# A change to a kernel

A Trainium2 kernel in Tile. Each change is traced through the code before it is run; then its result is given, and at the end why.

## The inputs

The reference program's inputs, by name, type and shape:

~~~text
x: float32 [8, 256, 512]
fside_S2_0: float32 [256]
ctx_2048: float32 [8, 256, 512]
mask_BxSx4224_bf0: bool [8, 256, 1056]
L0_attn_Wq: float32 [512, 512]
L0_attn_Wk: float32 [128, 512]
L0_attn_Wv: float32 [128, 512]
L0_attn_Wo: float32 [512, 512]
L0_attn_lambda_q1: float32 [16]
L0_attn_lambda_k1: float32 [16]
L0_attn_lambda_q2: float32 [16]
L0_attn_lambda_k2: float32 [16]
L0_attn_ln_w: float32 [32]
L0_xattn_k: float32 [32, 512]
L0_ffn_gate_up_proj: float32 [8, 704, 512]
L0_ffn_down_proj: float32 [8, 512, 352]
L0_ffn_router_w: float32 [8, 512]
L1_attn_w_qkv: float32 [1536, 512]
L1_attn_w_o: float32 [512, 512]
L1_xattn_wq: float32 [512, 512]
L1_xattn_wk: float32 [512, 512]
L1_xattn_wv: float32 [512, 512]
L1_xattn_wo: float32 [512, 512]
L1_ffn_W_gate: float32 [16, 512]
L1_ffn_W_qkv: float32 [1536, 512]
~~~

## The kernel

This version passes the check below. Parts that the changes do not touch are left out, as marked.

~~~python
import math
from bisect import insort
from contextlib import ExitStack
import concourse.bass as bass
import concourse.tile as tile
from concourse import mybir
from concourse._compat import with_exitstack
from concourse.masks import make_identity
F32 = mybir.dt.float32
BF16 = mybir.dt.bfloat16
AF = mybir.ActivationFunctionType
ALU = mybir.AluOpType
AX = mybir.AxisListType
PSUM = bass.MemoryType.PSUM
P = 128
B, S, D = 8, 256, 512
NT = B * S // P
TPG = 4
NG = NT // TPG
GT = TPG * P
KB = D // P
# ... lines 22 to 27 left out
NH = S // NHEAD
# ... lines 29 to 31 left out
NB = 2 * B * S // P + E - 1
NS = 2 * B * S // P + E // 2
ROWS = B * S + P
# ... lines 35 to 37 left out
def decoder_kernel(ctx: ExitStack, tc: tile.TileContext, a: dict, out: bass.AP):
# ... lines 39 to 43 left out
    small = ctx.enter_context(tc.tile_pool(name="small", bufs=4))
# ... lines 45 to 69 left out
    ctx_d = dram.tile([P, KB, B * S], F32, tag="ctx_d", name="ctx_d")
# ... lines 71 to 77 left out
    def toeplitz(h):
        flat = filters[h].rearrange("m c -> (m c)")[KPAD - D :]
        return flat.rearrange("(m c) -> m c", c=KPAD - 1)[:, :D]
    flip = [0]
    def evacuate(dst, src):
        flip[0] ^= 1
        if flip[0]:
            nc.scalar.copy(dst, src)
        else:
            nc.vector.tensor_copy(dst, src)
    def wait_for(ins, name, reason):
        tc.add_manual_dep(
            ins,
            name,
            mybir.DependencyInfo(mybir.DependencyClass.Sync, mybir.DependencyReason.DATA),
            reason=reason,
        )
    def load_w(slot, at, src, cols, behind=None):
        view = slot[:, at : at + KB * cols].rearrange("p (k c) -> p k c", k=KB)
        ins = nc.sync.dma_start(out=view, in_=src.rearrange("(k p) c -> p k c", p=P))
        if behind:
            wait_for(ins.ins, behind, "not among the tokens' transfers")
        return view
    def rsqrt(dst, src, scale):
        n = dst.shape[-1]
        nc.gpsimd.tensor_scalar(dst, src, scale, EPS, ALU.mult, ALU.add)
        nc.gpsimd.tensor_tensor(dst, dst, neg_half[:, :n], ALU.pow)
    def moments(mv, src):
        st = small.tile([P, 6], F32, tag="bn_st", name="bn_st")
        nc.vector.bn_stats(out=st, in_=src)
        nc.vector.bn_aggr(out=mv, in_=st)
    def norm_later(dst, src, later=lambda f: f()):
        mv = small.tile([P, 2], F32, tag="bn_mv", name="bn_mv")
        moments(mv, src)
        rstd = small.tile([P, 1], F32, tag="rstd", name="rstd")
        later(lambda: rsqrt(rstd, mv[:, 1:2], 1.0))
        return lambda: nc.vector.tensor_scalar(
            dst, src, mv[:, 0:1], rstd, ALU.subtract, ALU.mult
        )
    def layernorm(dst, src):
        norm_later(dst, src)()
    def transpose(psum, dst, src, tag="tr"):
        pt = psum.tile([P, KB, P], F32, tag=tag, name="pt")
        for k in range(KB):
            nc.tensor.transpose(pt[:, k, :], src[:, k * P : (k + 1) * P], ident)
        evacuate(dst, pt)
    def project(ps, lhsT, rhs, n=KB):
        for k in range(n):
            nc.tensor.matmul(ps, lhsT=lhsT(k), rhs=rhs(k), start=(k == 0), stop=(k == n - 1))
    def columns_by_block(ps, dst, w, n, rhs):
        for k in range(KB):
            nc.tensor.matmul(
                ps[32 * k : 32 * k + 32, :],
                lhsT=w[:, n * k : n * k + 32],
                rhs=rhs(k),
                start=True,
                stop=True,
            )
        nc.scalar.copy(dst, ps)
    def sum_of_blocks(dst, pt, parts):
        for i in range(pt.shape[1]):
            nc.tensor.transpose(pt[:, i, :], parts[:, i * P : (i + 1) * P], ident)
        n = dst.shape[2]
        nc.vector.tensor_reduce(
            dst, pt.rearrange("p t (k r n) -> p t r n k", k=KB, n=n)[:, :, 0], AX.X, ALU.add
        )
    MM, TR = 0.86, 0.45
    def product_steps(tile, lhsT, rhs, done, cost=MM):
        ps = []
        def step(k):
            if k == 0:
                ps.append(tile())
            nc.tensor.matmul(
                ps[0], lhsT=lhsT(k), rhs=rhs(k), start=(k == 0), stop=(k == KB - 1)
            )
            if k == KB - 1:
                done(ps[0])
        return [(cost, lambda k=k: step(k)) for k in range(KB)]
    def turned(pools, dst, src, tag="mm"):
        pt = pools.tile([P, KB, P], F32, tag=tag, name="pt")
# ... lines 158 to 163 stand in the diff
            if ti == 0:
                xT.append(work.tile([P, KB, GT], F32, tag="xT", name="xT", bufs=1))
            turned(pools, xT[0][:, :, ti * P : (ti + 1) * P], x[g * TPG + ti])
        return xT, [(0, [(TR, lambda ti=ti: step(ti))]) for ti in range(TPG)]
    def add_norm_later(work, t, ps, at):
        r = work.tile([P, D], F32, tag="row", name="res", bufs=3)
        nc.vector.tensor_tensor(r, ps, x[t], ALU.add)
        at(1, "mid", norm_later(x[t], r, lambda f: at(0, "end", f)))
    class Pipeline:
        def __init__(self):
            self.steps = []
        def push(self, *stages):
            self.steps.append(list(stages))
            for step in reversed(self.steps):
                step.pop(0)()
            self.steps = [step for step in self.steps if step]
        def flush(self):
            while self.steps:
                for step in reversed(self.steps):
                    step.pop(0)()
                self.steps = [step for step in self.steps if step]
    def diff_attention():
        st0 = ctx.enter_context(ExitStack())
        wpool = st0.enter_context(tc.tile_pool(name="w_diff", bufs=1))
        w = wpool.tile([P, 7168], F32, tag="w", name="w_l0")
        wk = load_w(w, 2048, a["L0_attn_Wk"], P)
        wq_in = load_w(w, 0, a["L0_attn_Wq"], D)
        load_x(range(2, TPG))
        wv = load_w(w, 2560, a["L0_attn_Wv"], P)
        wo = w[:, 3072:5120].rearrange("p (k c) -> p k c", k=KB)
        for t in range(4):
            nc.sync.dma_start(
                out=wo[32 * t : 32 * t + 32],
                in_=a["L0_attn_Wo"][P * t : P * (t + 1), :].rearrange("(k d) c -> d k c", d=32),
            )
        lnw = const.tile([P, 1], F32, tag="lnw", name="lnw")
        for i in range(4):
            nc.sync.dma_start(out=lnw[32 * i : 32 * (i + 1), :], in_=a["L0_attn_ln_w"].unsqueeze(1))
        lv = const.tile([P, 4, HD0], F32, tag="lv", name="lv")
        for i, n in enumerate(("q1", "k1", "q2", "k2")):
            nc.sync.dma_start(
                out=lv[:, i, :],
                in_=a[f"L0_attn_lambda_{n}"].unsqueeze(0).broadcast_to([P, HD0]),
            )
        load_x(range(TPG, NT))
        spread_filters()
        wq = w[:, 5120:7168].rearrange("p (k c) -> p k c", k=KB)
        for i in range(KB):
            dst = wq[:, :, i * P : (i + 1) * P].rearrange("p k (n d) -> p k n d", d=HD0)
            src = wq_in.rearrange("p k (n i d) -> p k i n d", i=4, d=HD0)[:, :, i]
            for k in range(KB):
                if i % 2:
                    nc.vector.tensor_copy(dst[:, k], src[:, k])
                else:
                    nc.gpsimd.tensor_copy(dst[:, k], src[:, k])
        half = const.tile([P, 2], F32, tag="half", name="half")
        for i in range(2):
            nc.vector.tensor_reduce(
                half[:, i : i + 1],
                ident.rearrange("p (s i d) -> p s i d", i=2, d=HD0)[:, :, i, :],
                AX.XY,
                ALU.add,
            )
        quad = const.tile([P, 4], F32, tag="quad", name="quad")
        nc.vector.tensor_reduce(quad, ident.rearrange("p (t d) -> p t d", t=4), AX.X, ALU.add)
        nc.vector.tensor_scalar(
            wo, wo, lnw, 1.0 - LAMBDA_INIT, ALU.mult, ALU.mult
        )
        lam = const.tile([P, 4], F32, tag="lam", name="lam")
        lp = const.tile([P, 2, HD0], F32, tag="lp", name="lp")
        for i in range(2):
            nc.vector.tensor_tensor(lp[:, i, :], lv[:, 2 * i, :], lv[:, 2 * i + 1, :], ALU.mult)
        nc.vector.tensor_reduce(lam[:, 0:2], lp, AX.X, ALU.add)
        nc.scalar.activation(lam[:, 0:2], lam[:, 0:2], AF.Exp)
        nc.vector.tensor_tensor(lam[:, 2:3], lam[:, 1:2], lam[:, 0:1], ALU.subtract)
        nlam = const.tile([P, 1], F32, tag="nlam", name="nlam")
        nc.vector.tensor_scalar(nlam, lam[:, 2:3], LAMBDA_INIT, None, ALU.subtract)
        clear_slots(wpool)
        def prepare(work, pools, g, at, here):
            qT = work.tile([P, KB, GT], F32, tag="qT", name="qT")
            kz = work.tile([P, 2, GT], F32, tag="kz", name="kz")
            v = work.tile([P, TPG, P], F32, tag="v", name="v", bufs=3)
            xT, turns = turned_group(work, pools, g)
            batches = [slice(b * S, (b + 1) * S) for b in range(2)]
            def values(ti, ps=[]):
                if ti == 0:
                    ps.append(pools.tile([P, TPG, P], F32, tag="mm", name="ps_v"))
                project(
                    ps[-1][:, ti, :],
                    lambda k: xT[0][:, k, ti * P : (ti + 1) * P],
                    lambda k: wv[:, k, :],
                )
                if ti == TPG - 1:
                    nc.scalar.copy(v, ps.pop())
            values_steps = [(MM, lambda ti=ti: values(ti)) for ti in range(TPG)]
            def keys(tokens):
                def done(ps):
                    for i in range(2):
                        nc.scalar.mul(kz[:, i, tokens], ps, half[:, i : i + 1])
                n = tokens.stop - tokens.start
                return product_steps(
                    lambda: pools.tile([P, n], F32, tag="mm", name="ps_k"),
                    lambda k: wk[:, k, :],
                    lambda k: xT[0][:, k, tokens],
# ... lines 268 to 270 left out
            if g:
                need = turns + [(0, values_steps), (0, keys(slice(0, GT)))]
            else:
                need = turns[:2] + [(0, keys(batches[0]))]
                need += [(3, steps) for _, steps in turns[2:]]
                need += [(8, keys(batches[1])), (9, values_steps)]
            for b, tokens in enumerate(batches):
                for c, first in enumerate((0, 1, 4, 5)):
                    block = feature_block(pools, qT, xT, wq, 0, c, HD0**-0.5, tokens)
                    need.append((8 * b + first, block))
            need.sort(key=lambda piece: piece[0])
            if g == NG - 1:
                for t in range(2):
                    load_context(work, t)
                for t in range(NT):
                    slot = 16 * g + 6 + t
                    at(slot - here, "fill", [(TR, lambda t=t: turn_context(work, pools, t))])
            return (
                need,
                lambda rows, c, at, n: qT[rows, c // 4 * 2 + c % 2, at : at + n],
                lambda rows, c, at, n: kz[rows, c // 2 % 2, at : at + n],
# ... lines 292 to 297 left out
        def turn_context(work, pools, t):
            c = work.tile([P, KB, P], F32, tag="cT", name="cT")
            turned(pools, c, cx.pop(t))
# ... lines 301 to 303 left out
        def gather(work, pools, at, yT, n, c, o, r):
# ... lines 305 to 309 left out
            d = work.tile([P, S], F32, tag="second", name="second")
# ... lines 311 to 315 left out
            def sums():
                ps = pools.tile([P, 2, 4], F32, tag="mm", name="ps_ss")
# ... lines 318 to 328 left out
                at(1, "fill", [(TR / 2, lambda: scale(wide))])
            def scale(wide):
                pt = pools.tile([P, 2, P], F32, tag="mm", name="pt_rr")
# ... lines 332 to 336 left out
                if k == 1:
                    last.extend(out_tile(work, pools, 2 * n + i, yT, at) for i in range(2))
                    for steps in last:
                        at(0, "fill", steps[: KB - 1])
                elif k == KB - 1:
                    for steps in last:
                        at(0, "fill", steps[KB - 1 :])
# ... lines 344 to 346 left out
        def squares(n):
            n = n % 2 * KB * S
            return w[:, n : n + KB * S].rearrange("p (k s) -> p k s", k=KB)
        def out_tile(work, pools, t, yT, at):
            return out_block(pools, yT, t % 2, wo, lambda ps: add_norm_later(work, t, ps, at))
        def finish(work, pools, t0, yT, at):
            cost = 2 * (0.4 + TR + KB * MM)
# ... lines 354 to 362 left out
            means = work.tile([P, S], F32, tag="means", name="means", bufs=1)
            def sums():
                ps = pools.tile([P, S], F32, tag="mm", name="ps_ss")
# ... lines 366 to 376 left out
                pt = pools.tile([P, 2, P], F32, tag="mm", name="pt_ss")
# ... lines 378 to 386 left out
            def roots(i, rr):
# ... lines 388 to 396 left out
                at(apart + 1, "fill", [(TR, lambda: scaled(i))])
            def scaled(i):
                pt = pools.tile([P, KB, P], F32, tag="mm", name="pt_rr")
# ... lines 400 to 413 left out
    def long_conv(router, load_experts, xh, ch, ps_t, meanwhile):
        skip = a["fside_S2_0"]
        with ExitStack() as st:
# ... lines 417 to 420 left out
            sk = work.tile([P, S], F32, tag="skip", name="skip", bufs=1)
            nc.sync.dma_start(out=sk, in_=skip.unsqueeze(0).broadcast_to([P, S]))
            tokens = ctx_d.rearrange("p k (b i s) -> p k b i s", b=B, i=2)
            for i in range(2):
                for k in range(KB):
                    nc.sync.dma_start(out=ch[i][:, k], in_=tokens[:, k, :, i, :])
# ... lines 427 to 500 left out
        at = pool.tile([P, m], F32, tag="fm_at", name="fm_at")
# ... lines 502 to 528 left out
    def experts(rt):
# ... lines 530 to 540 left out
        def load_gu_last(pieces):
            k = KB - 1
            gu[k] = [p[:, : E * FF].rearrange("p (e c) -> p e c", c=FF) for p in pieces]
# ... lines 544 to 553 left out
        before = rt.tile([P, P], F32, tag="before", name="before")
# ... lines 555 to 558 left out
        slots = rt.tile([P, 2, NT], mybir.dt.int32, tag="slots", name="slots")
# ... lines 560 to 574 left out
        def router(work, rows_late):
# ... lines 576 to 598 left out
            def route(ps_t, xv, half):
                tiles = list(range(half, NT, 2))
# ... lines 601 to 621 left out
                def logits():
                    pt = ps_t.tile([P, PH // 2, P], F32, tag="tr", name="pt_r")
                    i, rows = part.pop()
                    sum_of_blocks(raw[:, i : i + PH // 2, :], pt, rows)
                def token_tile(i, pool):
# ... lines 627 to 636 left out
                    xn.append(r)
# ... lines 638 to 642 left out
                    if (i + 1) % (PH // 2) == 0:
                        j = i + 1 - PH // 2
                        rows = pool.tile([P, D], F32, tag="rpart", name="rpart", bufs=1)
                        columns_by_block(
                            ps_t.tile([P, D], F32, tag="tr", name="ps_r"),
                            rows,
# ... lines 649 to 652 left out
                        part.append((j, rows))
# ... lines 654 to 676 left out
                def send():
# ... lines 678 to 690 left out
                    for i, t in enumerate(tiles):
                        for j in range(2):
# ... lines 693 to 703 left out
                            if half == 0:
                                sent.append(ins.ins.name)
# ... lines 706 to 717 left out
        def block_table(ps_t, counts, half):
# ... lines 719 to 725 left out
            for row, step in ((full, P), (blk, 1)):
                nc.gpsimd.iota(
                    row,
                    pattern=[[step, row.shape[-1]]],
# ... lines 730 to 800 left out
        def blocks(ps_t, buffers, late_tokens, meanwhile):
            with ExitStack() as st:
# ... lines 803 to 807 left out
                def load(b):
# ... lines 809 to 826 left out
                    if half == 0:
                        tc.declare_no_dep(
                            ins.ins,
                            group="dispatch1",
                            reason="all slots of these blocks are of tokens of the first half",
                        )
                        for name in sent:
                            wait_for(ins.ins, name, "the tokens of the first half")
# ... lines 835 to 838 left out
                for i, (f0, m) in enumerate(FCH):
# ... lines 840 to 844 left out
                    dn.append(d)
                xT = {}
                def turn(b):
                    xT[b] = work.tile([P, KB, P], F32, tag="xT", name="xT_b")
                    if b < NE:
                        turned(ps_t, xT[b], xb[b][2], "tr")
                    else:
                        transpose(ps_t, xT[b], xb[b][2])
                def gate_up(b, between=lambda: None):
                    e, row, _ = xb.pop(b)
                    x_b = xT.pop(b)
# ... lines 856 to 869 left out
                    behind.append((b, e, row, h))
                def turn_hidden():
# ... lines 872 to 880 left out
                    turned_h.append((b, e, row, hT))
                def down():
                    b, e, row, hT = turned_h.pop(0)
                    po = psum.tile([P, D], F32, tag="o", name="po_m")
                    for i, (_, m) in enumerate(FCH):
# ... lines 886 to 947 left out
                assert NB - NS <= len(buffers)
# ... lines 949 to 961 left out
        def combine(t, buffers):
# ... lines 963 to 965 left out
            def load():
                ins = nc.sync.dma_start(out=x[t], in_=xd[t])
                if t > 1:
                    wait_for(ins.ins, arrived[t - 2], "the rows of an earlier tile")
# ... lines 970 to 976 left out
                arrived.append(ins.ins.name)
            def add(later=lambda f: f()):
# ... lines 979 to 982 left out
                norm.append(norm_later(x[t], x[t], later))
            return load, add, lambda: norm[0]()
        return clear_slots, load_experts, load_gu_last, router, blocks, combine, wide
    def causal_attention(name, prepare, finish, upb=KB, gather=None):
# ... lines 987 to 992 left out
        with ExitStack() as st:
# ... lines 994 to 999 left out
            for i in range(2):
                neg.append(work.tile([P, 3, 4, upb], F32, tag=f"neg{i}", name="neg", bufs=1))
                n = work.tile([P, 2, 4, 32], BF16, tag=f"terms{i}", name="terms", bufs=1)
                nc.vector.memset(n, 0.0)
                terms.append(n)
# ... lines 1005 to 1012 left out
            def maxima(u):
                g, b, c = unit(u)
                q, k, _ = groups[g]
                ps = ps_sc.tile([P, 4, D], F32, tag="sc", name="ps_q")
                block = ps[:, :, : 3 * P].rearrange("p s (j k) -> p s j k", j=3)
                for j, (i, keys) in enumerate(((0, 0), (1, 1), (1, 0))):
                    for s in range(4):
                        rows = slice(32 * s, 32 * s + 32)
                        nc.tensor.matmul(
                            block[:, s, j, :],
                            lhsT=q(rows, c, b * S + i * P, P),
                            rhs=k(rows, c, b * S + keys * P, P),
# ... lines 1025 to 1027 left out
                d = work.tile([P, 3, 4, P], F32, tag="rows", name="rows", bufs=1 if name == "s" else 2)
                nc.scalar.copy(d.rearrange("p j s k -> p s j k"), block)
                rows = d[:, 0:2].rearrange("p j s k -> p (j s) k")
                nc.gpsimd.affine_select(
                    out=rows,
                    in_=rows,
# ... lines 1034 to 1053 left out
            def turn(n):
                ps = pools.tile([P, 2, P], F32, tag="mm", name="ps_n")
# ... lines 1056 to 1064 left out
                negT[n] = work.tile([P, S], BF16, tag="negT", name="negT")
                nc.scalar.copy(negT[n], ps.rearrange("p i c -> p (i c)"))
            def weights(u):
                g, b, c = unit(u)
                q, k, _ = groups[g]
                ps = ps_sc.tile([P, 4, D], F32, tag="sc", name="ps_k")
                block = ps[:, :, : 3 * P].rearrange("p s (j q) -> p s j q", j=3)
                for j in range(2):
                    at = 1 if j else slice(0, 3, 2)
                    for s in range(4):
                        rows = slice(32 * s, 32 * s + 32)
                        nc.tensor.matmul(
                            block[:, s, at, :],
                            lhsT=k(rows, c, b * S + j * P, P),
                            rhs=q(rows, c, b * S + j * P, P * (2 - j)),
# ... lines 1080 to 1082 left out
                    for s in range(4):
                        rows = slice(32 * s, 32 * s + 32)
                        nc.tensor.matmul(
                            block[:, s, at, :],
                            lhsT=take[rows, c : c + 1].broadcast_to([32, P]),
                            rhs=negT[u // upb][rows, j * P :],
# ... lines 1089 to 1094 left out
                    out=p[:, 0:2].rearrange("p j s q -> p (j s) q"),
                    in_=p[:, 0:2].rearrange("p j s q -> p (j s) q"),
                    compare_op=ALU.is_ge,
                    fill=0.0,
                    base=0,
                    pattern=[[0, 8], [1, P]],
                    channel_multiplier=-1,
                )
                if u < units - upb:
                    nc.gpsimd.tensor_tensor(p[:, 3], p[:, 1], p[:, 2], ALU.add)
            def products(u):
                g, b, c = unit(u)
                v = groups[g][2]
                p = pT.pop(u)
                late = u >= units - upb
                spare = late and u % 2
                ps = (pools if spare else ps_pv).tile(
                    [P, 2, S], F32, tag="mm" if spare else "pv", name="ps_pv"
                )
                for j in range(2):
                    for s in range(4):
                        nc.tensor.matmul(
                            ps[32 * s : 32 * s + 32, 0, j * P :],
                            lhsT=v(2 * b + j, 4 * c + s),
                            rhs=p[:, 1, s, :] if j else p[:, 0:3:2, s, :],
                            start=(j == 0),
                            stop=(j == 1),
                        )
                first = p[:, 0:3:2] if late else p[:, 0:4:3]
                for j in range(2 if late else 1):
                    for s in range(4):
                        nc.tensor.matmul(
                            ps[32 * s : 32 * s + 32, 1, j * P :],
                            lhsT=ones_v,
                            rhs=p[:, 1, s, :] if j else first[:, :, s, :],
                            start=(j == 0),
                            stop=(j == 1 or not late),
                        )
                r = work.tile([P, S], F32, tag="rsum", name="rsum")
                nc.vector.reciprocal(r, ps[:, 1, :])
                if c == 0:
                    yT[u // upb] = work.tile([P, KB, S], F32, tag="yT", name="yT_b")
                if gather:
                    gather(work, pools, at, yT[u // upb], u // upb, c, ps[:, 0, :], r)
                else:
                    nc.vector.tensor_tensor(yT[u // upb][:, c, :], ps[:, 0, :], r, ALU.mult)
            upg = 2 * upb
            units = upg * NG
            wait = upb + 1
            lag = wait + 1
            now = [0]
            events = {}
            queue, after, current = [], [], []
            due = [0]
            def at(slots, place, f):
                if place == "due mid":
                    at(slots, "mid", lambda: insort(queue, f, key=lambda piece: piece[0]))
                elif place == "fill":
                    after.append((now[0] + slots, f))
                    after.sort(key=lambda piece: piece[0])
                else:
                    events.setdefault((now[0] + slots, place), []).append(f)
            def happen(place):
                for f in events.pop((now[0], place), []):
                    f()
            def fill(budget):
                while budget > 0.3:
                    if not current:
                        if after and after[0][0] <= now[0]:
                            due[0] = units + 99
                            current.extend(after.pop(0)[1])
                        elif queue:
                            due[0], steps = queue.pop(0)
                            current.extend(steps)
                        else:
                            return 0.0
                    c, f = current.pop(0)
                    f()
                    budget -= c
                return budget
# ... lines 1175 to 1181 stand in the diff
                    while current:
                        c, f = current.pop(0)
                        f()
                        spent += c
                    if queue and queue[0][0] <= slot:
                        due[0], steps = queue.pop(0)
                        current.extend(steps)
                return spent
            def pressure(u):
                total = most = 0.0
                begun = [(due[0], current)] if current and due[0] < units + 99 else []
                for slot, steps in begun + queue:
                    total += sum(c for c, _ in steps)
                    most = max(most, total / max(1, slot - u))
                return most
            def sums(u):
                nonlocal per_batch
                if lag <= u < units + lag:
                    products(u - lag)
                    if (u - lag) % upb == upb - 1:
                        n = (u - lag) // upb
                        per_batch = finish(work, pools, 2 * n, yT.pop(n), at)
            begin(0)
            need(0)
            per_batch = 0.0
            left = 0.0
            for u in range(units + lag + 2):
                now[0] = u
                happen("start")
                rate = max(2.4, pressure(u) + per_batch / upb)
                if u < units:
                    largest = maxima(u)
                    short = max(0.0, min(0.8, rate - 1.8))
                    if rate > 2.7:
                        short += (rate - 2.7) / 2
                    left = fill(left + short)
                    sums(u)
                    happen("mid")
                    if u >= wait:
                        weights(u - wait)
                    if u % upg == upb and u // upg + 1 < NG:
                        begin(u // upg + 1)
                    left = fill(left + rate - short - MM) - need(u + 1)
                    if u and u % upb == 0:
                        turn(u // upb - 1)
                    left = fill(left + MM)
                    largest()
                    if u % upb == upb - 1:
                        split(u // upb)
                else:
                    if u < units + wait:
                        weights(u - wait)
                    sums(u)
                    happen("mid")
                    left = fill(left + rate) - need(u + 1)
                    if u == units:
                        turn(B - 1)
                happen("end")
            while after or current or events:
                now[0] += 1
                happen("start")
                happen("mid")
                fill(9.0)
                happen("end")
    def feature_block(pools, r, xT, w, at, c, scale=1.0, tokens=slice(0, GT)):
        cs = slice(at + c * P, at + (c + 1) * P)
        n = tokens.stop - tokens.start
        return product_steps(
            lambda: pools.tile([P, n], F32, tag="mm", name="ps_f"),
            lambda k: w[:, k, cs],
            lambda k: xT[0][:, k, tokens],
            lambda ps: nc.scalar.mul(r[:, c, tokens], ps, scale),
            MM * n / GT,
        )
    def token_block(pools, xT, w, at, ti, done):
        return product_steps(
            lambda: pools.tile([P, D], F32, tag="mm", name="ps_t"),
            lambda k: xT[0][:, k, ti * P : (ti + 1) * P],
            lambda k: w[:, k, at : at + D],
            done,
        )
    def out_block(pools, yT, i, w, done):
        return product_steps(
            lambda: pools.tile([P, D], F32, tag="mm", name="ps_o"),
            lambda k: yT[:, k, i * P : (i + 1) * P],
            lambda k: w[:, k, :],
            done,
        )
    def self_weights(w, behind):
        return load_w(w, 0, a["L1_attn_w_qkv"], 3 * D, behind), load_w(
            w, 3 * D * KB, a["L1_attn_w_o"], D, behind
        )
    def self_attention(wqkv, wo, arrive):
        with tc.manual_schedule(engines={mybir.EngineType.DVE, mybir.EngineType.Pool}):
            first = [arrive(t) for t in range(2)]
            for load, _, _ in first:
                load()
            roots = []
            for _, add, _ in first:
                add(roots.append)
            for root, (_, _, norm) in zip(roots, first):
                root()
                norm()
        def prepare(work, pools, g, at, here):
# ... lines 1286 to 1292 stand in the diff
                at(slot - here + 1, "mid", lambda: add(lambda f: at(0, "end", f)))
                at(slot - here + 2, "mid", norm)
            def value(ti, slot):
                return slot, token_block(
                    pools, xT, wqkv, 2 * D, ti, lambda ps: nc.scalar.copy(v[:, ti, :], ps)
                )
            hold = {(0, 1): 2, (1, 0): 5, (1, 1): 6}
# ... lines 1300 to 1306 stand in the diff
                        (slot, feature_block(pools, qT, xT, wqkv, 0, c, HD1**-0.5, tokens))
                    )
                    pieces.append((slot, feature_block(pools, kT, xT, wqkv, D, c, 1.0, tokens)))
                late = 9 if g == NG - 1 else 7
                for ti in range(2 * b, 2 * b + 2):
                    pieces.append(value(ti, late if b else 5))
                pieces.sort(key=lambda piece: piece[0])
                if g == 0 and b == 1:
                    for t in range(2, TPG):
                        arriving(t, 0, ("start", "end")[t % 2])
                if (g, b) in hold:
                    for slot, steps in pieces:
                        at(hold[g, b] - here, "due mid", (2 * KB * g + slot, steps))
                else:
                    need += pieces
            need.sort(key=lambda piece: piece[0])
            if g + 1 < NG:
                for ti in range(TPG):
                    arriving((g + 1) * TPG + ti, 1 + ti if g == 0 else 2 * KB * g - 1 + ti, "end")
            return (
                need,
                lambda rows, c, at, n: qT[rows, c, at : at + n],
                lambda rows, c, at, n: kT[rows, c, at : at + n],
                lambda k, h: v[:, k, 32 * h : 32 * h + 32],
            )
        def finish(work, pools, t0, yT, at):
            for i in range(2):
                done = lambda ps, t=t0 + i: add_norm_later(work, t, ps, at)
                at(1, "fill", out_block(pools, yT, i, wo, done))
            return 2 * KB * MM
        causal_attention("s", prepare, finish)
    def cross_weights(w):
        return [
            load_w(w, i * D * KB, a[f"L1_xattn_{n}"], D)
            for i, n in enumerate(("wq", "wk", "wv", "wo"))
        ]
    def quadrants(m):
        return [[m[:, 2 * j : 2 * j + 2, i * S : (i + 1) * S] for j in range(2)] for i in range(2)]
    def seven_weights(work, w, eng):
        (a11, a12), (a21, a22) = quadrants(w)
        sums = [work.tile([P, 2, S], F32, tag="ws", name="ws", bufs=9) for _ in range(3)]
        eng.tensor_tensor(sums[0], a21, a22, ALU.add)
        eng.tensor_tensor(sums[1], sums[0], a11, ALU.subtract)
        eng.tensor_tensor(sums[2], a12, sums[1], ALU.subtract)
        eng.tensor_tensor(a21, a11, a21, ALU.subtract)
        return a11, a12, sums[1], a21, a22, sums[0], sums[2]
    def seven_tokens(work, xT):
        (b11, b21), (b12, b22) = quadrants(xT)
        t = work.tile([P, 4, 2, S], F32, tag="ts", name="ts", bufs=1)
        nc.vector.tensor_tensor(t[:, 0], b12, b11, ALU.subtract)
        nc.gpsimd.tensor_tensor(t[:, 2], b22, b12, ALU.subtract)
        nc.vector.tensor_tensor(t[:, 1], b22, t[:, 0], ALU.subtract)
        nc.vector.tensor_tensor(t[:, 3], b21, t[:, 1], ALU.subtract)
        return b11, b21, t[:, 1], t[:, 2], t[:, 3], t[:, 0], b22
    def seven_products(work, pools, weights, tokens, dst, token_major=False):
        def product(n):
            ps = pools.tile([P, 2, S], F32, tag="mm", name="ps_7")
            rows, cols = (tokens, weights) if token_major else (weights, tokens)
            for i in range(2):
                project(
                    ps[:, i, :],
                    lambda k: rows[n][:, k, i * P : (i + 1) * P],
                    lambda k: cols[n][:, k, :],
                    n=2,
                )
            return ps
        def part(name):
            return work.tile([P, 2, S], F32, tag=name, name=name, bufs=1)
        p1, u2, u3 = part("p1"), part("u2"), part("u3")
        add = lambda out, ps, other: nc.vector.tensor_tensor(out, ps, other, ALU.add)
        nc.scalar.copy(p1, product(0))
        add(dst(0, 0), product(1), p1)
        add(u2, product(2), p1)
        add(u3, product(3), u2)
        add(dst(1, 0), product(4), u3)
        ps = product(5)
        add(dst(1, 1), ps, u3)
        add(u2, ps, u2)
        add(dst(0, 1), product(6), u2)
    def cross_attention(wq, wk, wv, wo):
        scale = D**-0.5
        def batch(work, pools, ps_s, n, qT, kT, v, cx, ctxT):
            q0 = n % 2 * S
            sc, sm = [], []
            def scores():
                for i in range(2):
                    ps = ps_s.tile([P, 2 * S], F32, tag="sc", name="ps_x")
                    q = lambda k: qT[:, k, q0 + i * P : q0 + (i + 1) * P]
                    project(ps[:, :S], q, lambda k: ctxT[:, k, :])
                    project(ps[:, S:], q, lambda k: kT[:, k, q0 : q0 + S])
# ... lines 1397 to 1399 left out
                    sc.append(work.tile([P, 2 * S], F32, tag="sc", name="sc_x"))
                    sm.append(small.tile([P, 1], F32, tag="xsm", name="xsm"))
                    nc.scalar.activation(sc[i], ps, AF.Exp, bias=mx, scale=scale, accum_out=sm[i])
                    nc.vector.reciprocal(sm[i], sm[i])
            def products():
                pT = work.tile([P, KB, S], F32, tag="pT", name="pT_x", bufs=1)
                for i in range(2):
                    transpose(pools, pT[:, :, i * P : (i + 1) * P], sc[i], "mm")
                yT.append(work.tile([P, KB, S], F32, tag="yT", name="yT_x", bufs=1))
                for f in range(0, KB, 2):
                    po = pools.tile([P, 2, S], F32, tag="pv", name="po_x", bufs=2)
# ... lines 1411 to 1420 left out
                    ps = pools.tile([P, D], F32, tag="mm", name="ps_o")
# ... lines 1422 to 1430 left out
        with ExitStack() as st:
# ... lines 1432 to 1438 left out
            for g in range(NG):
                ctxs = []
                for n in range(2 * g, 2 * g + 2):
                    cx = work.tile([P, 2, D], F32, tag="cx", name="cx_x")
                    nc.sync.dma_start(out=cx, in_=cin[:, 2 * n : 2 * n + 2, :])
                    ctxT = work.tile([P, KB, S], F32, tag="ctxT", name="ctxT_x")
                    nc.sync.dma_start(out=ctxT, in_=ctx_d[:, :, n * S : (n + 1) * S])
                    ctxs.append((cx, ctxT))
                xT = work.tile([P, KB, GT], F32, tag="xT", name="xT", bufs=1)
                for ti in range(TPG):
                    transpose(pools, xT[:, :, ti * P : (ti + 1) * P], x[g * TPG + ti], "mm")
                x7 = seven_tokens(work, xT)
# ... lines 1451 to 1457 left out
                v = work.tile([P, TPG, D], F32, tag="v", name="v_x", bufs=1)
# ... lines 1459 to 1468 left out
    def routed_attention(wqkv, wg):
        idx = index_row(const, H1, "idx_h")
        def prepare(work, pools, g, at, here):
            qT = work.tile([P, KB, GT], F32, tag="qT", name="qT")
            kT = work.tile([P, GT], F32, tag="kT1", name="kT1")
            v = work.tile([P, TPG, HD1], F32, tag="v1", name="v1_r")
            k4 = work.tile([P, TPG, 4, HD1], F32, tag="k4", name="k4")
            ind = work.tile([P, TPG, H1], F32, tag="ind", name="ind")
            itop = work.tile([P, TPG, H1], F32, tag="itop", name="itop")
            part = work.tile([P, GT], F32, tag="gpart", name="gpart", bufs=1)
            def gate_parts():
                columns_by_block(
                    pools.tile([P, GT], F32, tag="mm", name="ps_g"), part, wg, H1, lambda k: xT[0][:, k, :]
                )
            def gates():
                pt = pools.tile([P, TPG, P], F32, tag="mm", name="pt_g")
                gate = work.tile([P, TPG, H1], F32, tag="gate", name="gate")
                sum_of_blocks(gate, pt, part)
                softmax_small(work, gate, H1)
                top = work.tile([P, TPG], F32, tag="top", name="top")
                first_max(work, gate, H1, idx, top, ind)
                nc.vector.tensor_tensor(
                    itop, ind, top.unsqueeze(2).broadcast_to([P, TPG, H1]), ALU.mult
                )
            def chosen(dst, ps, by):
# ... lines 1494 to 1500 left out
                nc.vector.tensor_reduce(dst, sel.rearrange("p h d -> p d h"), AX.X, ALU.add)
            def key(ti, ps):
                k = k4[:, ti]
                chosen(k[:, 0, :], ps, ind[:, ti, :])
                nc.vector.tensor_copy(k[:, 1:4, :], k[:, 0:1, :].broadcast_to([P, 3, HD1]))
            def keys_turned():
                pt = pools.tile([P, TPG, P], F32, tag="mm", name="pt_k")
                for ti in range(TPG):
                    nc.tensor.transpose(
                        pt[:, ti, :], k4[:, ti].rearrange("p r d -> p (r d)"), ident
                    )
                nc.scalar.copy(kT, pt.rearrange("p t q -> p (t q)"))
            xT, need = turned_group(work, pools, g)
            need.append((0, [(MM, gate_parts)]))
            need.append((0, feature_block(pools, qT, xT, wqkv, 0, 0, HD1**-0.5)))
            need.append((0, [(TR, gates)]))
            need.append((0, feature_block(pools, qT, xT, wqkv, 0, 1, HD1**-0.5)))
            for ti in range(TPG):
                need.append(
                    (0, token_block(pools, xT, wqkv, D, ti, lambda ps, ti=ti: key(ti, ps)))
                )
            need.append((0, feature_block(pools, qT, xT, wqkv, 0, 2, HD1**-0.5)))
            need.append((0, [(TR, keys_turned)]))
            for c in range(3, KB):
                need.append((c, feature_block(pools, qT, xT, wqkv, 0, c, HD1**-0.5)))
            for ti in range(TPG):
                need.append(
                    (
                        5 + ti // 2 * (4 if g == NG - 1 else 2),
                        token_block(
                            pools, xT, wqkv, 2 * D, ti,
                            lambda ps, ti=ti: chosen(v[:, ti, :], ps, itop[:, ti, :]),
# ... lines 1533 to 1535 left out
            return (
                need,
                lambda rows, c, at, n: qT[rows, c, at : at + n],
                lambda rows, c, at, n: kT[rows, at : at + n],
                lambda k, h: v[:, k, :],
            )
        def finish(work, pools, t0, yT, at):
            def out(i):
                t = t0 + i
                ps = pools.tile([P, KB, P], F32, tag="mm", name="ps_y")
# ... lines 1546 to 1549 left out
            for i in range(2):
                at(1, "fill", [(TR, lambda i=i: out(i))])
            return 2 * TR
# ... lines 1553 to 1633 left out
def kernel(**inputs):
# ... lines 1635 to 1648 left out
    out = nc.dram_tensor("out_0", (B, S, D), F32, kind="ExternalOutput").ap()
# ... lines 1650 to 1653 left out
~~~

## The check

Each version is built for the chip and then run in the instruction-level simulator with its race detector on. The run must end, and the outputs must be finite and agree with the reference within bounds. A version can fail by a data race, a semaphore race, a deadlock, NaN or inf, wrong values, a read of memory that it has not written, or a refusal by the build. The simulator fills memory that was never written with NaN and refuses most reads of bytes that still belong to an earlier tile. Tile gives a tile its slot at its first write; tiles of one tag take their slots in the order in which the code first writes them, while other ready work may be reordered; a deadlock over slots is found when the kernel is built.

## Change 1, to the kernel above

~~~diff
--- before.py
+++ after.py
@@ -158,6 +158,19 @@
         for k in range(KB):
             nc.tensor.transpose(pt[:, k, :], src[:, k * P : (k + 1) * P], ident)
         nc.scalar.copy(dst, pt)
+    class Batches(list):
+        def __getitem__(self, at):
+            rows, k, tokens = at
+            b = tokens.start // S
+            return list.__getitem__(self, b)[rows, k, tokens.start - b * S : tokens.stop - b * S]
+    def turned_batches(work, pools, g):
+        xT = Batches()
+        def step(ti):
+            if ti % 2 == 0:
+                xT.append(work.tile([P, KB, S], F32, tag="xT", name="xT", bufs=3))
+            dst = list.__getitem__(xT, ti // 2)
+            turned(pools, dst[:, :, ti % 2 * P : (ti % 2 + 1) * P], x[g * TPG + ti])
+        return [xT], [(0, [(TR, lambda ti=ti: step(ti))]) for ti in range(TPG)]
     def turned_group(work, pools, g):
         xT = []
         def step(ti):
@@ -1175,7 +1188,7 @@
             def begin(g):
                 pieces, *groups[g] = prepare(work, pools, g, at, now[0])
                 queue.extend((upg * g + slot, steps) for slot, steps in pieces)
-                assert queue == sorted(queue, key=lambda piece: piece[0])
+                queue.sort(key=lambda piece: piece[0])
             def need(slot):
                 spent = 0.0
                 while (current and due[0] <= slot) or (queue and queue[0][0] <= slot):
@@ -1286,7 +1299,7 @@
             qT = work.tile([P, KB, GT], F32, tag="qT", name="qT")
             kT = work.tile([P, KB, GT], F32, tag="kT", name="kT")
             v = work.tile([P, TPG, D], F32, tag="v", name="v_s")
-            xT, turns = turned_group(work, pools, g)
+            xT, turns = turned_batches(work, pools, g)
             def arriving(t, slot, place):
                 load, add, norm = arrive(t)
                 at(slot - here, place, load)
@@ -1300,7 +1313,7 @@
             need = []
             for b in range(2):
                 tokens = slice(b * S, (b + 1) * S)
-                pieces = [(b * KB - 1, steps) for _, steps in turns[2 * b : 2 * b + 2]]
+                pieces = [(b * KB - (2 if g else 1), steps) for _, steps in turns[2 * b : 2 * b + 2]]
                 for c in range(KB):
                     slot = b * KB + c
                     pieces.append(
~~~

### Trace

1. Hunks in the diff's order.
   - Hunk 1 adds `class Batches(list)` and `turned_batches`. Tag "xT" in `work` becomes tiles `[P, KB, S]` with `bufs=3`; the PSUM tag "mm" is used through `turned`.
   - Hunk 2 replaces the sortedness assert in `begin` by `queue.sort(...)`. It touches host-side order only.
   - Hunk 3 makes `self_attention.prepare` call `turned_batches`.
   - Hunk 4 moves the turns' slot from `b * KB - 1` to `b * KB - 2` for g > 0. Group 0 keeps -1 and 3.

2. Indexing. `turned_batches` returns `[xT]`, so the consumer's `xT[0]` is the `Batches` object.
   - `feature_block` evaluates `xT[0][:, k, tokens]`, which passes the tuple (slice, k, slice). For tokens 0:256, b = 0 and the local slice is 0:256. For 256:512, b = 1 and the local slice is again 0:256.
   - `token_block` uses `ti * P : (ti + 1) * P`. For ti = 1 this is 128:256, with b = 0 and local 128:256. For ti = 2 it is 256:384, with b = 1 and local 0:128. For ti = 3 the local slice is 128:256.
   - No request straddles two batches, since every feature call passes `tokens = slice(b * S, (b + 1) * S)`.
   - `list.__getitem__(self, b)` bypasses the override, and so does `list.__getitem__(xT, ti // 2)`. There is no recursion, and an absent batch would raise IndexError.

3. Who writes each tile. Steps ti = 0 and 2 append a tile; steps 0 and 1 fill columns 0:128 and 128:256 of batch 0, and steps 2 and 3 do so for batch 1. `turned` does four PE transposes into an "mm" tile and one `nc.scalar.copy(dst, pt)` into `[P, 4, 128]`. Both halves are therefore written in full. ScalarE may read PSUM and write SBUF, and the matmuls still take their `xT` operands from SBUF with 128 partitions and 256 or 128 columns.

4. Can a product be traced before both halves of its batch are? Within one (g, b), the turns carry the smallest key, and the sort keeps the two in order.
   - For g = 0, b = 0 the keys are turns -1, features 0 to 3, values 5. `need(0)` traces the turns and the slot-0 features before the loop.
   - For g = 0, b = 1 the pieces are inserted at u = 2 with turns 3, features 4 to 7, values 7.
   - For g = 1 the keys are turns 6, features 8 to 11, values 13, then turns 10, features 12 to 15, values 15. `insort` places equal keys to the right, so the two turns stay ordered.
   - For g = 3 the second batch has turns 26, features 28 to 31, values 33.
   - `lhsT(k)` and `rhs(k)` are called inside `step`, when the tile already exists. The lookup always finds its batch.

5. Is the queue sorted wherever `insort` or `queue[0]` relies on it? `begin(2)` runs at u = 12, when group 1 may still hold keys up to 15 while group 2 brings turns at 14. The old assert would fail here. `queue.sort` is stable and leaves `current` alone, so a half-issued product is finished first by `fill` or `need`. After the sort, `queue[0]` is again the earliest deadline, which is what `need` tests.

6. The earlier slot pulls the turns forward, so the question is whether `x` is ready.
   - Group 1: tile 4 + ti is loaded at slot 1 + ti "end", added at 2 + ti "mid" and normalised at 3 + ti "mid". Tiles 4 and 5 are ready at u = 3 and 4, and their pieces enter at u = 5. Tiles 6 and 7 are ready at the "mid" of u = 5 and 6, and their pieces enter at the "mid" of u = 6. The insertion only queues; the steps run in a later `fill`.
   - Group g + 1 for g ≥ 1: the load is at 8g - 1 + ti, the norm at 8g + 1 + ti. For ti = 3 the norm falls in the "mid" of u = 8g + 4. `begin(g + 1)` stands after `happen("mid")` and `weights` in that same u. For group 2 that is u = 12, and x[11] is normalised first.
   - Tiles 2 and 3 of group 0 are normalised at the "mid" of u = 2, and the hold of (0, 1) is also 2.
   Every transpose thus follows the write of its `x` tile in the program, and Tile orders that pair.

7. Slots of "xT". Tiles are numbered n = 2g + b, and n + 3 takes the slot of n. A stuck build would need the first write of n + 3 to be traced ahead of a reader of n.
   - Tile 3 is (1, 1), turns at key 10; the last readers of tile 0 are the values at 5.
   - Tile 4 is (2, 0), turns at 14; the last readers of tile 1 have key 7.
   - Tile 5 is (2, 1), turns at 18; the last readers of tile 2, (1, 0), have key 13.
   - Tile 7 is (3, 1), turns at 26; tile 4's readers end at 21.
   The late key 33 belongs to tile 7, which has no successor. With only two slots, tile 2 at key 6 would precede tile 0's and tile 1's readers closely: tile 0 ends at 5, but tile 3 at 10 against tile 1 at 7 also holds. Three slots leave one to spare.

8. Could the earlier turns block "mm"? A turn's "mm" tile waits on the ScalarE copy, which waits only for an xT slot whose readers are earlier in the code, as step 7 counts. Those readers need "mm" tiles that are first written earlier still. The wait chain runs backwards in program order and closes no cycle. `qT`, `kT` and `v` are first written by features and values, whose keys did not change relative to each other.

9. Deadlines of consumers. `maxima(8g)` needs the slot-8g features, forced by `need(8g)` at the end of the previous trip. `products` for unit 8g runs at 8g + 6, after values at 8g + 5. The last batch's first unit, 28, has products at 34, after values at 33. These are unchanged. `pressure` sees smaller slots, divides by `max(1, slot - u)` and only raises the rate, which moves work earlier.

10. Write-after-read on the residual: `add_norm_later` writes `x[t]` in `finish`, long after the group's turn read it, and Tile tracks that access.

11. Space. Before, one tile of 4 × 512 × 4 = 8192 bytes; after, three of 4 × 256 × 4 = 4096 bytes, 12288 in all. Growth is 4 KiB per partition. The pool openings and the weights resident at that time are in left-out lines, so the total cannot be formed; `bufs=1 if name == "s" else 2` on "rows" hints that this phase is not roomy. This remains the one open risk. PSUM allocation is unchanged.

12. Weighing. Indexing, ownership, order and slot reuse all close on printed lines. The riskiest new access is the write of tile n + 3 into tile n's slot, closed by the keys of step 7 together with `queue.sort`. What could still fail first is a build refusal for 4 KiB, which nothing printed shows. The forecast is a pass.

Verdict before the run: it passes the check (chance of passing: 77 in 100).

### Result

The version passed the check. It also gave the right result on a Trainium2 chip.

## Why change 1 passed

A near version deadlocked:

~~~text
DeadlockException: Deadlock detected!
Tile xT_9405 (needed by I-9411, InstTensorCopy from kernel.py::160) is waiting for a slot of tag 'xT' (without tag= or offset=, a tile's tag is its name) of pool 's_work' (bufs=1); all of that tag's slots are held by xT_9029.
Tile ps_f_9424 (needed by I-9425, InstMatmult from kernel.py::150) is waiting for a slot of tag 'mm' of pool 's_ps' (bufs=3); all of that tag's slots are held by ps_f_9418, pt_9406, pt_9412.
If the tiles on a line above must be live at the same time, raise bufs= for their tag or give some of them another tag.
  line 1650, in kernel: with tile.TileContext(nc) as tc:
~~~

From that version to this one:

~~~diff
--- before.py
+++ after.py
@@ -159,4 +159,17 @@
             nc.tensor.transpose(pt[:, k, :], src[:, k * P : (k + 1) * P], ident)
         nc.scalar.copy(dst, pt)
+    class Batches(list):
+        def __getitem__(self, at):
+            rows, k, tokens = at
+            b = tokens.start // S
+            return list.__getitem__(self, b)[rows, k, tokens.start - b * S : tokens.stop - b * S]
+    def turned_batches(work, pools, g):
+        xT = Batches()
+        def step(ti):
+            if ti % 2 == 0:
+                xT.append(work.tile([P, KB, S], F32, tag="xT", name="xT", bufs=3))
+            dst = list.__getitem__(xT, ti // 2)
+            turned(pools, dst[:, :, ti % 2 * P : (ti % 2 + 1) * P], x[g * TPG + ti])
+        return [xT], [(0, [(TR, lambda ti=ti: step(ti))]) for ti in range(TPG)]
     def turned_group(work, pools, g):
         xT = []
@@ -1287,5 +1300,5 @@
             kT = work.tile([P, KB, GT], F32, tag="kT", name="kT")
             v = work.tile([P, TPG, D], F32, tag="v", name="v_s")
-            xT, turns = turned_group(work, pools, g)
+            xT, turns = turned_batches(work, pools, g)
             def arriving(t, slot, place):
                 load, add, norm = arrive(t)
~~~

Risk: turns brought forward to `b * KB - (2 if g else 1)` overtake older work. Group 1's first turns get key 8 - 2 = 6, ahead of group 0's key-7 features; group 2's get 14, ahead of group 1's key-15 features and values. Those pieces still read the older `xT`.

The near version has the same keys, but `turned_group` keeps one `[P, KB, GT]` tile per group with `bufs=1`. Its message follows: `xT_9405`, wanted by the copy `nc.scalar.copy(dst, pt)`, waits for `xT_9029`. Meanwhile `pt_9406` and `pt_9412` hold two of three "mm" slots and `ps_f_9418` the third, so `ps_f_9424` gets none. `ps_f_9424` is likely a product still reading `xT_9029`; which groups these are is not named.

`turned_batches` with `bufs=3` breaks the circle. Batch tile n + 3 takes tile n's slot: keys 10, 14, 18, 22, 26 against last readers 5, 7, 13, 15, 21. Each slot is free of readers queued later, so the copy can drain its "mm" tile.

The deciding rule comes from the message, the stated check and the `tc.manual_schedule` in `causal_attention`: a tile's first write waits for a slot of its tag, on an engine whose order is fixed it holds up everything written after it, and a cycle of such waits is refused at build.

The trace in hindsight. Step 7 decided it, with step 8 carrying the slot order over to "mm". Step 7 has one false phrase: tile 2 at key 6 "would precede tile 0's and tile 1's readers". Tile 0's last readers have key 5, so it follows them; it precedes only tile 1's key-7 readers. The step also skips tile 6: key 22 against tile 3's last readers at 15, which holds too. Step 8's "waits only for an xT slot" is false: the copy also reads `pt`, so it waits for the four transposes; the conclusion stands. Step 11 rested on left-out pool lines; the build settles its 4 KiB growth.

To carry over. When queued work that writes a new tile is moved ahead of products reading the older tile of that tag, compare each first write's key with the last reader's key of the tile whose slot it takes, and count the shared PSUM slots held meanwhile.
